# A change to a kernel

A Trainium2 kernel in raw Bass. Each change is traced through the code before it is run; then its result is given, and at the end why.

## The inputs

From the reference program:

~~~python
kernel_name = 'mk_seq_preln_d1_jaxref_r8_e4fd31'
_drawn_inputs = setup_inputs
def setup_inputs(seed: int=0):
    np.random.seed(seed)
    _w = jnp.asarray
    def _L0_attn_setup():
        import jax, jax.numpy as jnp
        import numpy as np
        HIDDEN = 256
        NUM_HEADS = 16
        HEAD_DIM = 128
        WINDOW = 128
        ROPE_THETA = 10000.0
        B, L = (1, 512)
        def _apply_rotary(x, cos, sin):
            d2 = x.shape[-1] // 2
            x1, x2 = (x[..., :d2], x[..., d2:])
            return jnp.concatenate([x1 * cos - x2 * sin, x2 * cos + x1 * sin], axis=-1)
        key = jax.random.key(seed)
        k0, k1, k2, k3, k4 = jax.random.split(key, 5)
        s = 1.0 / np.sqrt(HIDDEN)
        return {'hidden_states': jax.random.normal(k0, (B, L, HIDDEN), dtype=jnp.float32), 'wq': jax.random.normal(k1, (HIDDEN, NUM_HEADS * HEAD_DIM), dtype=jnp.float32) * s, 'wk': jax.random.normal(k2, (HIDDEN, NUM_HEADS * HEAD_DIM), dtype=jnp.float32) * s, 'wv': jax.random.normal(k3, (HIDDEN, NUM_HEADS * HEAD_DIM), dtype=jnp.float32) * s, 'wo': jax.random.normal(k4, (NUM_HEADS * HEAD_DIM, HIDDEN), dtype=jnp.float32) * s}
    _L0_attn_in = _L0_attn_setup()
    def _L0_ffn_setup():
        import jax, jax.numpy as jnp
        import numpy as np
        EPS = 1e-08
        def _bit_quant(w):
            scale = jnp.maximum(jnp.mean(jnp.abs(w)), EPS)
            w_ternary = jnp.clip(jnp.round(w / scale), -1.0, 1.0)
            return w + jax.lax.stop_gradient(w_ternary - w)
        key = jax.random.key(seed)
        k = jax.random.split(key, 5)
        emb, dff = (256, 1024)
        B, S = (4, 256)
        x = jax.random.normal(k[0], (B, S, emb), dtype=jnp.float32)
        w1 = jax.random.normal(k[1], (dff, emb), dtype=jnp.float32) * 0.02
        b1 = jax.random.normal(k[2], (dff,), dtype=jnp.float32) * 0.02
        w2 = jax.random.normal(k[3], (emb, dff), dtype=jnp.float32) * 0.02
        b2 = jax.random.normal(k[4], (emb,), dtype=jnp.float32) * 0.02
        return {'x': x, 'w1': w1, 'b1': b1, 'w2': w2, 'b2': b2}
    _L0_ffn_in = _L0_ffn_setup()
    _d = {'L0_attn_hidden_states': _L0_attn_in['hidden_states'], 'L0_attn_wq': _L0_attn_in['wq'], 'L0_attn_wk': _L0_attn_in['wk'], 'L0_attn_wv': _L0_attn_in['wv'], 'L0_attn_wo': _L0_attn_in['wo'], 'L0_ffn_w1': _L0_ffn_in['w1'], 'L0_ffn_b1': _L0_ffn_in['b1'], 'L0_ffn_w2': _L0_ffn_in['w2'], 'L0_ffn_b2': _L0_ffn_in['b2']}
    _x0 = _d['L0_attn_hidden_states']
    _d['L0_attn_hidden_states'] = jax.random.normal(jax.random.fold_in(jax.random.key(seed), 1), (1, 1024, 256), dtype=_x0.dtype)
    del _x0
    return _d
def setup_inputs(seed=0):
    import zlib
    import numpy as np
    out = dict(_drawn_inputs(seed))
    spreads = {}
    factors = {'L0_ffn_b1': 42.62, 'L0_ffn_b2': 64.0}
    for name, (base, spread) in spreads.items():
        noise = np.random.default_rng([zlib.crc32(name.encode()), seed]).standard_normal(out[name].shape)
        drawn = base * np.exp(spread * noise) if base else spread * noise
        out[name] = jnp.asarray(drawn.astype(out[name].dtype))
    for name, factor in factors.items():
        out[name] = (out[name] * factor).astype(out[name].dtype)
    return out
~~~

## The kernel

This version passes the check below.

~~~python
from contextlib import ExitStack
import concourse.bass as bass
from concourse import mybir
P = 128
ALU = mybir.AluOpType
ACT = mybir.ActivationFunctionType
AX = mybir.AxisListType
F32 = mybir.dt.float32
F32R = mybir.dt.float32r
BIG = 3.4028234663852886e38
def preln_block_kernel(nc, x, wq, wk, wv, wo, w1t, b1, w2t, b2, cos_t, sin_t, in_prev, mask_t, ident, out):
    T, D = x.shape
    HD = P
    HEADS = wq.shape[1] // HD
    PAIRS = HEADS // 2
    NT = T // P
    KD = D // P
    F = w1t.shape[1]
    NF = F // P
    HALF = T // 2
    SCALE = float(HD) ** -0.5
    EPS_LN = 1e-5
    EPS_Q = 1e-8
    NW = D * F
    CHUNKS = 4 * HEADS
    STEPS = 4 * HEADS
    assert T == 1024 and D == 256 and F == 1024
    with ExitStack() as ctx:
        def sb(name, shape, dt=F32):
            return ctx.enter_context(nc.sbuf_tensor(name, shape, dt))
        def bank(name):
            return ctx.enter_context(nc.psum_tensor(name, [P, 512], F32))
        def sem(name):
            return ctx.enter_context(nc.semaphore(name))
        xres = sb("xres", [P, NT, D])
        xnorm = sb("xnorm", [P, NT, D])
        xT_hi = sb("xT_hi", [P, KD, T], F32R)
        xT_lo = sb("xT_lo", [P, KD, T], F32R)
        qk_raw = [sb(f"qk_raw{a}", [P, 2, KD, HD]) for a in range(2)]
        qk_hi = [sb(f"qk_hi{a}", [P, 2, KD, HD], F32R) for a in range(2)]
        qk_lo = [sb(f"qk_lo{a}", [P, 2, KD, HD], F32R) for a in range(2)]
        v_raw = sb("v_raw", [P, KD, 2 * HD])
        v_hi = sb("v_hi", [P, KD, 2 * HD], F32R)
        v_lo = sb("v_lo", [P, KD, 2 * HD], F32R)
        o_raw = sb("o_raw", [P, 2, D])
        o_hi = [sb(f"o_hi{i}", [P, 2, D], F32R) for i in range(2)]
        o_lo = [sb(f"o_lo{i}", [P, 2, D], F32R) for i in range(2)]
        turn = [sb(f"turn{i}", [P, 512]) for i in range(4)]
        by_sin = [sb(f"by_sin{i}", [P, 512]) for i in range(2)]
        swapped = [sb(f"swapped{i}", [P, 512]) for i in range(2)]
        cos_sb = sb("cos_sb", [P, T])
        sin_sb = sb("sin_sb", [P, T])
        in_prev_sb = sb("in_prev_sb", [P, P], mybir.dt.int32)
        mask_sb = sb("mask_sb", [P, 2, P])
        nothing = sb("nothing", [P, P])
        no_prev = sb("no_prev", [P, P])
        ident_sb = sb("ident_sb", [P, P])
        probs = [sb(f"probs{i}", [P, 2, P]) for i in range(2)]
        negmax = sb("negmax", [P, 2, 2])
        rowsum = sb("rowsum", [P, 2, 2])
        rinv = sb("rinv", [P, 2, 2])
        probsT = sb("probsT", [P, 2, 2, P])
        v_sb = sb("v_sb", [P, NT, 2 * HD])
        gT_hi = sb("gT_hi", [P, NF, T], F32R)
        gT_lo = sb("gT_lo", [P, NF, T], F32R)
        def rot_hi(head, w):
            return gT_hi[:, 2 * (head % 2) + w]
        def rot_lo(head, w):
            return gT_lo[:, 2 * (head % 2) + w]
        def oT_hi(head):
            return gT_hi[:, 4 + head % 4]
        def oT_lo(head):
            return gT_lo[:, 4 + head % 4]
        w1_raw = sb("w1_raw", [P, KD * F])
        w2_raw = sb("w2_raw", [P, NF * D])
        w1_sb = sb("w1_sb", [P, KD, F], F32R)
        w2_sb = sb("w2_sb", [P, NF, D], F32R)
        b1_sb = sb("b1_sb", [P, NF])
        b2_sb = sb("b2_sb", [P, D])
        stats = sb("stats", [P, NT, 6])
        mv = sb("mv", [P, NT, 2])
        rstd = sb("rstd", [P, NT])
        var_eps = sb("var_eps", [P, NT])
        minus_half = sb("minus_half", [P, NT])
        mean_ones = sb("mean_ones", [P, P])
        abs_sum = sb("abs_sum", [P, 2, 4])
        mean_abs = sb("mean_abs", [P, 2])
        thr = sb("thr", [P, 2, 2])
        final = xnorm
        PR = [bank(f"PR{i}") for i in range(2)]
        SC = [bank(f"SC{i}") for i in range(2)]
        PT = bank("PT")
        OT = bank("OT")
        VO = [bank(f"VO{i}") for i in range(2)]
        x_in = [sem(f"x_in{i}") for i in range(4)]
        sin_in = [sem(f"sin_in{i}") for i in range(2)]
        cos_in = [sem(f"cos_in{i}") for i in range(2)]
        mask_in = sem("mask_in")
        ident_in = sem("ident_in")
        bias_in = sem("bias_in")
        w12_in = sem("w12_in")
        qk_in = [sem(f"qk_in{a}") for a in range(2)]
        v_in = sem("v_in")
        o_in = sem("o_in")
        swap_in = [sem(f"swap_in{i}") for i in range(2)]
        consts_set = sem("consts_set")
        nothing_set = sem("nothing_set")
        no_prev_set = sem("no_prev_set")
        bn_done = sem("bn_done")
        aggr_done = sem("aggr_done")
        var_ready = sem("var_ready")
        rstd_ready = sem("rstd_ready")
        xn_ready = sem("xn_ready")
        xt_ready = sem("xt_ready")
        xt_hi_done = sem("xt_hi_done")
        xt_lo_done = sem("xt_lo_done")
        qkhi_done = sem("qkhi_done")
        qklo_done = sem("qklo_done")
        vhi_done = sem("vhi_done")
        vlo_done = sem("vlo_done")
        ohi_done = sem("ohi_done")
        olo_done = sem("olo_done")
        proj_done = sem("proj_done")
        cos_done = sem("cos_done")
        sin_done = sem("sin_done")
        rot_done = sem("rot_done")
        rothi_done = sem("rothi_done")
        rotlo_done = sem("rotlo_done")
        scores_done = sem("scores_done")
        merged = sem("merged")
        negmax_done = sem("negmax_done")
        exp_done = sem("exp_done")
        rinv_done = sem("rinv_done")
        scaled = sem("scaled")
        pt_done = sem("pt_done")
        pt_masked = sem("pt_masked")
        pv_done = sem("pv_done")
        othi_done = sem("othi_done")
        otlo_done = sem("otlo_done")
        v_done = sem("v_done")
        v_copied = sem("v_copied")
        wo_done = sem("wo_done")
        wo_added = sem("wo_added")
        abs_done = sem("abs_done")
        mean_done = sem("mean_done")
        mean_read = sem("mean_read")
        thr_done = sem("thr_done")
        below_done = sem("below_done")
        tern_done = sem("tern_done")
        h_done = sem("h_done")
        gelu_done = sem("gelu_done")
        ghi_done = [sem("ghi_dve"), sem("ghi_act")]
        glo_done = sem("glo_done")
        b2_added = sem("b2_added")
        y_done = sem("y_done")
        fin_done = sem("fin_done")
        out_done = sem("out_done")
        LP = STEPS - 8
        def step(n):
            if n < LP:
                return n // 4, n % 4
            s = n - LP
            return 2 * PAIRS - 2 + s // 2 % 2, 2 * (s // 4) + s % 2
        def chunk(m):
            if m < LP:
                return m // 4, m % 4
            s = m - LP
            return 2 * PAIRS - 2 + s // 2 % 2, 2 * (s // 4) + s % 2
        step_of = {step(n): n for n in range(STEPS)}
        chunk_of = {chunk(m): m for m in range(CHUNKS)}
        def fills(n):
            if n >= LP:
                e = 4 * PAIRS
                return ((("v", e - 3),), (("v", e - 2),), (("v", e - 1),), (("o", e - 8),), (("o", e - 7),),
                        (("o", e - 4), ("o", e - 3)), (("o", e - 6),), (("o", e - 5),))[n - LP]
            if n < 2:
                return (("v", n + 2),)
            p, s = n // 8, n % 8
            if s == 7:
                return (("v", 4 * p + 4),)
            if s < 3:
                return (("v", 4 * p + s + 1),) if p > 0 else ()
            return (("o", 4 * p + s - 7),) if p > 0 else ()
        in_banks = [("v", 0), ("v", 1)] + [f for n in range(STEPS) for f in fills(n)]
        in_banks += [("o", 4 * PAIRS - 2), ("o", 4 * PAIRS - 1)]
        o_at = {i: at for at, i in enumerate(i for kind, i in in_banks if kind == "o")}
        def before_in_bank(kind, i):
            at = in_banks.index((kind, i))
            earlier = [f for f in in_banks[:at] if f[1] % 2 == i % 2]
            return earlier[-1] if earlier else None
        def half_of(c):
            return slice((c // 2) * HALF, (c // 2 + 1) * HALF)
        MEANS_AT = 20
        BELOW_AT = 25
        PIECES = 8
        def piece(k, i):
            w = (w1_raw, w2_raw)[k][:] if i is None else (w1_raw, w2_raw)[k][:, i * 512:(i + 1) * 512]
            d = (w1_sb, w2_sb)[k][:].rearrange("p a b -> p (a b)")[:, i * 512:(i + 1) * 512]
            return w, d
        hb = [PR[0], PR[1], SC[0], SC[1]]
        yb = [VO[0], VO[1], SC[0], SC[1], VO[0], VO[1], PT, OT]
        xt_banks = {(0, 0): SC, (0, 1): SC, (1, 0): PR, (1, 1): [PT, OT]}
        block = ctx.enter_context(nc.Block())
        @block.sync
        def _(sp):
            xv = x.rearrange("(t p) d -> p t d", p=P)
            ov = out.rearrange("(t p) d -> p t d", p=P)
            def load_head(head):
                a = head % 2
                for w, src in ((0, wq), (1, wk)):
                    s = src.rearrange("(k p) n -> p k n", p=P)
                    sp.dma_start(qk_raw[a][:, w], s[:, :, head * HD:(head + 1) * HD]).then_inc(qk_in[a], 16)
            def load_v(pair):
                s = wv.rearrange("(k p) n -> p k n", p=P)
                sp.dma_start(v_raw[:], s[:, :, pair * 2 * HD:(pair + 1) * 2 * HD]).then_inc(v_in, 16)
            def load_o(pair):
                s = wo[pair * 2 * HD:(pair + 1) * 2 * HD, :].rearrange("(a p) n -> p a n", p=P)
                sp.dma_start(o_raw[:], s).then_inc(o_in, 16)
            def load_table(half, table):
                hs = slice(half * HALF, (half + 1) * HALF)
                if table is cos_sb:
                    sp.dma_start(cos_sb[:, hs], cos_t[:, hs]).then_inc(cos_in[half], 16)
                else:
                    for to, fr in ((0, HD // 2), (HD // 2, 0)):
                        sp.dma_start(sin_sb[to:to + HD // 2, hs], sin_t[fr:fr + HD // 2, hs]).then_inc(sin_in[half], 16)
            def load_w12(i):
                if i < 4:
                    fs = slice(i * F // 4, (i + 1) * F // 4)
                    sp.dma_start(w1_raw[:].rearrange("p (k f) -> p k f", k=KD)[:, :, fs],
                                 w1t.rearrange("(k p) f -> p k f", p=P)[:, :, fs]).then_inc(w12_in, 16)
                else:
                    fs = slice((i - 4) * NF // 4, (i - 3) * NF // 4)
                    sp.dma_start(w2_raw[:].rearrange("p (f n) -> p f n", f=NF)[:, fs],
                                 w2t.rearrange("(f p) n -> p f n", p=P)[:, fs]).then_inc(w12_in, 16)
            def swap(m):
                sp.wait_ge(sin_done, m + 1)
                for to, fr in ((0, HD // 2), (HD // 2, 0)):
                    sp.dma_start(swapped[m % 2][to:to + HD // 2, :],
                                 by_sin[m % 2][fr:fr + HD // 2, :]).then_inc(swap_in[m % 2], 16)
            for i in range(2):
                sp.dma_start(xres[:, 2 * i:2 * i + 2], xv[:, 2 * i:2 * i + 2]).then_inc(x_in[i], 16)
            load_head(0)
            sp.dma_start(ident_sb[:], ident).then_inc(ident_in, 16)
            for i in range(2, 4):
                sp.dma_start(xres[:, 2 * i:2 * i + 2], xv[:, 2 * i:2 * i + 2]).then_inc(x_in[i], 16)
            load_table(0, sin_sb)
            load_v(0)
            load_table(0, cos_sb)
            load_table(1, sin_sb)
            load_table(1, cos_sb)
            load_head(1)
            swap(0)
            sp.dma_start(in_prev_sb[:], in_prev).then_inc(mask_in, 16)
            sp.dma_start(mask_sb[:].rearrange("p b q -> p (b q)"), mask_t).then_inc(mask_in, 16)
            swap(1)
            swap(2)
            sp.wait_ge(qklo_done, 1)
            load_head(2)
            swap(3)
            sp.wait_ge(vlo_done, 1)
            load_v(1)
            sp.wait_ge(qklo_done, 2)
            load_head(3)
            load_o(0)
            for n in range(STEPS - 4):
                p, s = n // 8, n % 8
                swap(n + 4)
                if 1 <= n <= 8:
                    load_w12(n - 1)
                if n == 10:
                    sp.dma_start(b1_sb[:], b1).then_inc(bias_in, 16)
                    sp.dma_start(b2_sb[:], b2.rearrange("(a d) -> a d", a=1).broadcast_to([P, D])).then_inc(bias_in, 16)
                if s == 3 and p < PAIRS - 2:
                    sp.wait_ge(qklo_done, 2 * p + 3)
                    load_head(2 * p + 4)
                if s == 7 and p < PAIRS - 2:
                    sp.wait_ge(qklo_done, 2 * p + 4)
                    load_head(2 * p + 5)
                if s == 5 and p < PAIRS - 2:
                    sp.wait_ge(vlo_done, p + 2)
                    load_v(p + 2)
                if s == 1 and p > 0:
                    sp.wait_ge(olo_done, p)
                    load_o(p)
            pieces = [(0, 2), (2, 4), (4, 6), (6, 7), (7, 8)]
            for t0, t1 in pieces:
                sp.wait_ge(fin_done, t1)
                sp.dma_start(ov[:, t0:t1], final[:, t0:t1]).then_inc(out_done, 16)
            sp.wait_ge(out_done, 16 * len(pieces))
        @block.tensor
        def _(pe):
            mm = nc.tensor.matmul
            def transpose_x(ln, half):
                banks = xt_banks[ln, half]
                if ln == 0 and half == 1:
                    pe.wait_ge(xt_lo_done, 2)
                if ln == 1 and half == 0:
                    pe.wait_ge(cos_done, CHUNKS)
                if ln == 1 and half == 1:
                    pe.wait_ge(pt_masked, STEPS)
                    pe.wait_ge(otlo_done, STEPS)
                for t in range(4):
                    pe.wait_ge(xn_ready, ln * NT + half * 4 + t + 1)
                    for kd in range(KD):
                        tr = nc.tensor.transpose(banks[kd][:, t * P:(t + 1) * P],
                                                 xnorm[:, half * 4 + t, kd * P:(kd + 1) * P], ident_sb[:])
                        if t == 3:
                            tr.then_inc(xt_ready, 1)
            def keep_warm(bank, products):
                for _ in range(products):
                    mm(bank[:, 0:P], mean_ones[:], mean_ones[:], start=True, stop=True)
            def bank_free(kind, i):
                user = before_in_bank(kind, i)
                if user is not None:
                    pe.wait_ge(*((v_copied, user[1] + 1) if user[0] == "v" else (wo_added, o_at[user[1]] + 1)))
            def project(m, split=None):
                head, c = chunk(m)
                a = head % 2
                if c == 0:
                    pe.wait_ge(qklo_done, head + 1)
                if m >= 2:
                    pe.wait_ge(cos_done, m - 1)
                n = 0
                for kd in range(KD):
                    if split is not None:
                        pe.wait_ge(xt_lo_done, split + kd + 1)
                    for wt, xt in ((qk_lo[a], xT_hi), (qk_hi[a], xT_lo), (qk_hi[a], xT_hi)):
                        last = mm(PR[m % 2][:], wt[:, c % 2, kd], xt[:, kd, half_of(c)],
                                  start=(n == 0), stop=(n == 3 * KD - 1))
                        n += 1
                last.then_inc(proj_done, 1)
            def project_v(v):
                p, c = v // 4, v % 4
                if c == 0:
                    pe.wait_ge(vlo_done, p + 1)
                bank_free("v", v)
                for i in range(2):
                    t = 2 * c + i
                    n = 0
                    for kd in range(KD):
                        for xt, wt in ((xT_hi, v_lo), (xT_lo, v_hi), (xT_hi, v_hi)):
                            last = mm(VO[v % 2][:, i * 256:(i + 1) * 256], xt[:, kd, t * P:(t + 1) * P], wt[:, kd],
                                      start=(n == 0), stop=(n == 3 * KD - 1))
                            n += 1
                last.then_inc(v_done, 1)
            def project_out(w):
                p, c = w // 4, w % 4
                if c == 0:
                    pe.wait_ge(olo_done, p + 1)
                pe.wait_ge(otlo_done, max(step_of[2 * p, c], step_of[2 * p + 1, c]) + 1)
                bank_free("o", w)
                for i in range(2):
                    t = 2 * c + i
                    n = 0
                    for a in range(2):
                        head = 2 * p + a
                        for ot, wt in ((oT_hi(head), o_lo[p % 2]), (oT_lo(head), o_hi[p % 2]), (oT_hi(head), o_hi[p % 2])):
                            last = mm(VO[w % 2][:, i * 256:(i + 1) * 256], ot[:, t * P:(t + 1) * P], wt[:, a],
                                      start=(n == 0), stop=(n == 5))
                            n += 1
                last.then_inc(wo_done, 1)
            def scores(n):
                head, j = step(n)
                if j % 2 == 0:
                    pe.wait_ge(rotlo_done, chunk_of[head, j + 1] + 1)
                if n >= 2:
                    pe.wait_ge(exp_done, 2 * n - 2)
                for i in range(2):
                    t = 2 * j + i
                    k0 = max(t - 1, 0)
                    o0 = i * 256 + (k0 - t + 1) * P
                    terms = ((rot_lo(head, 0), rot_hi(head, 1)), (rot_hi(head, 0), rot_lo(head, 1)),
                             (rot_hi(head, 0), rot_hi(head, 1)))
                    for p_, (q, k) in enumerate(terms):
                        last = mm(SC[n % 2][:, o0:(i + 1) * 256], q[:, t * P:(t + 1) * P], k[:, k0 * P:(t + 1) * P],
                                  start=(p_ == 0), stop=(p_ == 2))
                last.then_inc(scores_done, 1)
            def transpose_probs(n):
                pe.wait_ge(scaled, n + 1)
                if n > 0:
                    pe.wait_ge(pt_masked, n)
                if n == MEANS_AT:
                    pe.wait_ge(mean_read, 2)
                for i in range(2):
                    last = nc.tensor.transpose(PT[:, i * P:(i + 1) * P], probs[n % 2][:, i], ident_sb[:])
                last.then_inc(pt_done, 1)
            def weigh_v(n):
                head, j = step(n)
                a = head % 2
                pe.wait_ge(pt_masked, n + 1)
                pe.wait_ge(v_copied, 4 * (head // 2) + j + 1)
                if n > 0:
                    pe.wait_ge(otlo_done, n)
                for i in range(2):
                    t = 2 * j + i
                    b0 = 1 if t == 0 else 0
                    for b in range(b0, 2):
                        last = mm(OT[:, i * P:(i + 1) * P], v_sb[:, t - 1 + b, a * HD:(a + 1) * HD],
                                  probsT[:, i, b], start=(b == b0), stop=(b == 1))
                last.then_inc(pv_done, 1)
            def means_of_abs():
                pe.wait_ge(abs_done, 8)
                pe.wait_ge(pt_masked, MEANS_AT - 1)
                mm(PT[:, 256:264], mean_ones[:], abs_sum[:].rearrange("p k i -> p (k i)"),
                   start=True, stop=True).then_inc(mean_done, 1)
            def fill(n):
                for kind, i in fills(n):
                    (project_v if kind == "v" else project_out)(i)
            def ffn1(k):
                half, f = k // NF, k % NF
                if k == 0:
                    pe.wait_ge(tern_done, 4)
                if k in (2, 3):
                    pe.wait_ge(exp_done, 2 * STEPS)
                if k >= 4:
                    pe.wait_ge(glo_done, k - 3)
                if k in (10, 11):
                    pe.wait_ge(fin_done, k - 7)
                for kd in range(KD):
                    if f == 0:
                        pe.wait_ge(xt_lo_done, (2 + half) * KD + kd + 1)
                    for p_, xt in enumerate((xT_lo, xT_hi)):
                        last = mm(hb[k % 4][:], w1_sb[:, kd, f * P:(f + 1) * P],
                                  xt[:, kd, half * HALF:(half + 1) * HALF],
                                  start=(kd == 0 and p_ == 0), stop=(kd == KD - 1 and p_ == 1))
                last.then_inc(h_done, 1)
            def ffn2(g):
                tiles = (2 * g, 2 * g + 1)
                if g == 0:
                    pe.wait_ge(tern_done, 8)
                    pe.wait_ge(wo_added, 4 * PAIRS)
                if g == 2:
                    pe.wait_ge(fin_done, 2)
                if g == 3:
                    pe.wait_ge(xt_lo_done, 4 * KD)
                for f in range(NF):
                    if g % 2 == 0 or f == NF - 1:
                        pe.wait_ge(glo_done, (g // 2) * NF + f + 1)
                    for t in tiles:
                        for p_, gt in enumerate((gT_lo, gT_hi)):
                            last = mm(yb[t][:, 0:256], gt[:, f, t * P:(t + 1) * P], w2_sb[:, f],
                                      start=(f == 0 and p_ == 0), stop=(f == NF - 1 and p_ == 1))
                        if f == NF - 1:
                            last.then_inc(y_done, 1)
            pe.wait_ge(consts_set, 1)
            keep_warm(VO[0], 13)
            pe.wait_ge(ident_in, 16)
            transpose_x(0, 0)
            keep_warm(VO[0], 7)
            project(0, 0)
            project(1)
            project_v(0)
            project_v(1)
            transpose_x(0, 1)
            project(2, KD)
            project(3)
            for n in range(STEPS):
                scores(n)
                if n == MEANS_AT:
                    means_of_abs()
                if n > 0:
                    transpose_probs(n - 1)
                if n + 4 < CHUNKS:
                    project(n + 4)
                fill(n)
                if n == STEPS - 1:
                    transpose_x(1, 0)
                if n > 0:
                    weigh_v(n - 1)
            ffn1(0)
            ffn1(1)
            transpose_probs(STEPS - 1)
            ffn1(2)
            weigh_v(STEPS - 1)
            ffn1(3)
            project_out(4 * PAIRS - 2)
            ffn1(4)
            project_out(4 * PAIRS - 1)
            for k in range(5, NF):
                ffn1(k)
            ffn2(0)
            transpose_x(1, 1)
            ffn2(1)
            for k in range(NF, 2 * NF):
                ffn1(k)
            ffn2(2)
            ffn2(3)
        @block.scalar
        def _(act):
            copy = nc.scalar.copy
            def xt_hi(ln, half):
                banks = xt_banks[ln, half]
                for kd in range(KD):
                    act.wait_ge(xt_ready, ln * 4 + half * 2 + kd + 1)
                    copy(xT_hi[:, kd, half * HALF:(half + 1) * HALF], banks[kd][:]).then_inc(xt_hi_done, 1)
            def qkhi(head):
                a = head % 2
                act.wait_ge(qk_in[a], 32 * (head // 2 + 1))
                if head >= 2:
                    act.wait_ge(proj_done, 4 * (head - 1))
                copy(qk_hi[a][:], qk_raw[a][:]).then_inc(qkhi_done, 1)
            def vhi(pair):
                act.wait_ge(v_in, 16 * (pair + 1))
                if pair > 0:
                    act.wait_ge(v_done, 4 * pair)
                copy(v_hi[:], v_raw[:]).then_inc(vhi_done, 1)
            def ohi(pair):
                act.wait_ge(o_in, 16 * (pair + 1))
                if pair > 1:
                    act.wait_ge(wo_done, 4 * (pair - 1))
                copy(o_hi[pair % 2][:], o_raw[:]).then_inc(ohi_done, 1)
            def rothi(m):
                head, c = chunk(m)
                act.wait_ge(rot_done, m + 1)
                copy(rot_hi(head, c % 2)[:, half_of(c)], turn[m % 4][:]).then_inc(rothi_done, 1)
            def exps(n):
                act.wait_ge(negmax_done, n + 1)
                for i in range(2):
                    nc.scalar.activation(probs[n % 2][:, i], SC[n % 2][:, i * 256 + P:(i + 1) * 256], ACT.Exp,
                                         bias=negmax[:, n % 2, i:i + 1],
                                         accum_out=rowsum[:, n % 2, i:i + 1]).then_inc(exp_done, 1)
            def scale_probs(n):
                act.wait_ge(rinv_done, n + 1)
                for i in range(2):
                    last = nc.scalar.activation(probs[n % 2][:, i], probs[n % 2][:, i], ACT.Copy,
                                                scale=rinv[:, n % 2, i:i + 1])
                last.then_inc(scaled, 1)
            def copy_v(v):
                c = v % 4
                act.wait_ge(v_done, v + 1)
                copy(v_sb[:, 2 * c:2 * c + 2], VO[v % 2][:].rearrange("p (t n) -> p t n", t=2)).then_inc(v_copied, 1)
            def ot_hi(n):
                head, j = step(n)
                act.wait_ge(pv_done, n + 1)
                copy(oT_hi(head)[:, 2 * j * P:(2 * j + 2) * P], OT[:, 0:256]).then_inc(othi_done, 1)
            def abs_sums(i):
                act.wait_ge(w12_in, 16 * 8)
                raw, dest = piece(i // 4, i % 4)
                nc.scalar.activation(dest, raw, ACT.Abs,
                                     accum_out=abs_sum[:, i // 4, i % 4:i % 4 + 1]).then_inc(abs_done, 1)
            def gelu(k):
                act.wait_ge(h_done, k + 1)
                nc.scalar.activation(hb[k % 4][:], hb[k % 4][:], ACT.Gelu,
                                     bias=b1_sb[:, k % NF:k % NF + 1]).then_inc(gelu_done, 1)
            def ghi(k):
                hs = slice((k // NF) * HALF, (k // NF + 1) * HALF)
                act.wait_ge(gelu_done, k + 1)
                copy(gT_hi[:, k % NF, hs], hb[k % 4][:]).then_inc(ghi_done[1], 1)
            nc.scalar.preload_act_table(ACT.Exp)
            qkhi(0)
            xt_hi(0, 0)
            vhi(0)
            copy_v(0)
            xt_hi(0, 1)
            copy_v(1)
            rothi(0)
            qkhi(1)
            rothi(1)
            rothi(2)
            for n in range(STEPS):
                p, s = n // 8, n % 8
                if n >= 2:
                    ot_hi(n - 2)
                exps(n)
                if n == STEPS - 1:
                    xt_hi(1, 0)
                    ot_hi(n - 1)
                    nc.scalar.preload_act_table(ACT.Gelu)
                if n > 0:
                    for kind, i in fills(n - 1):
                        if kind == "v":
                            copy_v(i)
                scale_probs(n)
                if n + 3 < CHUNKS:
                    rothi(n + 3)
                if s == 1 and p < PAIRS - 1:
                    qkhi(2 * p + 2)
                if s == 3 and p < PAIRS - 1:
                    vhi(p + 1)
                if s == (4 if p == PAIRS - 2 else 5) and p < PAIRS - 1:
                    qkhi(2 * p + 3)
                if s == 7 and p < PAIRS - 1:
                    ohi(p)
                if s == 2 and p == PAIRS - 1:
                    ohi(p)
                if 10 <= n < 18:
                    abs_sums(n - 10)
            act.wait_ge(bias_in, 32)
            for k in range(2 * NF):
                gelu(k)
                if k == 1:
                    ot_hi(STEPS - 1)
                if k % 2 == 1:
                    ghi(k)
                if k == NF - 1:
                    xt_hi(1, 1)
        @block.vector
        def _(dve):
            tt = nc.vector.tensor_tensor
            def tile_stats(ln, t):
                if ln == 0:
                    dve.wait_ge(x_in[t // 2], 16)
                else:
                    dve.wait_ge(wo_added, max(o_at[4 * PAIRS - 8 + t // 2], o_at[4 * PAIRS - 4 + t // 2]) + 1)
                nc.vector.bn_stats(stats[:, t], xres[:, t]).then_inc(bn_done, 1)
            def moments(ln, half):
                hs = slice(half * 4, half * 4 + 4)
                for t in range(half * 4, half * 4 + 4):
                    dve.wait_ge(bn_done, ln * NT + t + 1)
                    nc.vector.bn_aggr(mv[:, t], stats[:, t]).then_inc(aggr_done, 1)
                dve.wait_ge(aggr_done, ln * NT + half * 4 + 4)
                nc.vector.tensor_scalar(var_eps[:, hs], mv[:, hs, 1], EPS_LN, None, ALU.add).then_inc(var_ready, 1)
            def normalise(ln, half):
                dve.wait_ge(rstd_ready, 2 * ln + half + 1)
                for t in range(half * 4, half * 4 + 4):
                    nc.vector.tensor_scalar(xnorm[:, t], xres[:, t], mv[:, t, 0:1], rstd[:, t:t + 1],
                                            ALU.subtract, ALU.mult).then_inc(xn_ready, 1)
            def xt_lo(ln, half):
                banks = xt_banks[ln, half]
                hs = slice(half * HALF, (half + 1) * HALF)
                for kd in range(KD):
                    dve.wait_ge(xt_hi_done, ln * 4 + half * 2 + kd + 1)
                    tt(xT_lo[:, kd, hs], banks[kd][:], xT_hi[:, kd, hs].bitcast(F32),
                       ALU.subtract).then_inc(xt_lo_done, 1)
            def times_table(dest, m, table):
                c = chunk(m)[1]
                if c % 2 == 0:
                    return nc.vector.scalar_tensor_tensor(dest[:], PR[m % 2][:], SCALE, table[:, half_of(c)],
                                                          ALU.mult, ALU.mult)
                return tt(dest[:], PR[m % 2][:], table[:, half_of(c)], ALU.mult)
            def times_sin(m):
                dve.wait_ge(proj_done, m + 1)
                if m >= 2:
                    dve.wait_ge(rot_done, m - 1)
                times_table(by_sin[m % 2], m, sin_sb).then_inc(sin_done, 1)
            def times_cos(m):
                if m >= 4:
                    dve.wait_ge(rotlo_done, m - 3)
                times_table(turn[m % 4], m, cos_sb).then_inc(cos_done, 1)
            def rotate(m):
                dve.wait_ge(swap_in[m % 2], 32 * (m // 2 + 1))
                dve.wait_ge(cos_done, m + 1)
                tt(turn[m % 4][:], turn[m % 4][:], swapped[m % 2][:], ALU.add).then_inc(rot_done, 1)
            def rotlo(m):
                head, c = chunk(m)
                dve.wait_ge(rothi_done, m + 1)
                tt(rot_lo(head, c % 2)[:, half_of(c)], turn[m % 4][:], rot_hi(head, c % 2)[:, half_of(c)].bitcast(F32),
                   ALU.subtract).then_inc(rotlo_done, 1)
            def merge(n):
                j = step(n)[1]
                dve.wait_ge(scores_done, n + 1)
                sc = SC[n % 2][:].rearrange("p (i b k) -> p i b k", i=2, b=2)
                if j == 0:
                    tt(sc[:, 0, 1], sc[:, 0, 1], no_prev[:], ALU.add)
                    nc.vector.copy_predicated(sc[:, 1, 1], in_prev_sb[:], sc[:, 1, 0]).then_inc(merged, 1)
                else:
                    nc.vector.copy_predicated(sc[:, :, 1], in_prev_sb[:].unsqueeze(1).broadcast_to([P, 2, P]),
                                              sc[:, :, 0]).then_inc(merged, 1)
                dve.wait_ge(merged, n + 1)
                nc.vector.tensor_reduce(negmax[:, n % 2], sc[:, :, 1], AX.X, ALU.max,
                                        negate=True).then_inc(negmax_done, 1)
            def inverse_sum(n):
                dve.wait_ge(exp_done, 2 * n + 2)
                nc.vector.reciprocal(rinv[:, n % 2], rowsum[:, n % 2]).then_inc(rinv_done, 1)
            def mask_pt(n):
                dve.wait_ge(pt_done, n + 1)
                if n > 0:
                    dve.wait_ge(pv_done, n)
                tt(probsT[:], PT[:, 0:256].rearrange("p (i q) -> p i q", i=2).unsqueeze(2).broadcast_to([P, 2, 2, P]),
                   mask_sb[:].unsqueeze(1).broadcast_to([P, 2, 2, P]), ALU.mult).then_inc(pt_masked, 1)
            def ot_lo(n):
                head, j = step(n)
                dve.wait_ge(othi_done, n + 1)
                ts = slice(2 * j * P, (2 * j + 2) * P)
                tt(oT_lo(head)[:, ts], OT[:, 0:256], oT_hi(head)[:, ts].bitcast(F32), ALU.subtract).then_inc(otlo_done, 1)
            def add_out(w):
                c = w % 4
                dve.wait_ge(wo_done, o_at[w] + 1)
                ts = slice(2 * c, 2 * c + 2)
                tt(xres[:, ts], VO[w % 2][:].rearrange("p (t d) -> p t d", t=2), xres[:, ts], ALU.add).then_inc(wo_added, 1)
            def mean_sums():
                dve.wait_ge(mean_done, 1)
                for k in range(2):
                    nc.vector.tensor_reduce(mean_abs[:, k:k + 1], PT[:, 256 + 4 * k:260 + 4 * k], AX.X,
                                            ALU.add).then_inc(mean_read, 1)
            def thresholds():
                dve.wait_ge(mean_read, 2)
                nc.vector.tensor_scalar(thr[:, :, 0], mean_abs[:], EPS_Q, 0.5, ALU.max, ALU.mult)
                nc.vector.tensor_scalar(thr[:, :, 1], mean_abs[:], EPS_Q, -0.5, ALU.max, ALU.mult).then_inc(thr_done, 1)
            def ternary(i):
                raw, dest = piece(i // 4, i % 4)
                dve.wait_ge(below_done, i + 1)
                if i == 0:
                    dve.wait_ge(thr_done, 1)
                nc.vector.scalar_tensor_tensor(dest, raw, thr[:, i // 4, 0:1], dest.bitcast(F32), ALU.is_gt,
                                               ALU.subtract).then_inc(tern_done, 1)
            def ghi(k):
                hs = slice((k // NF) * HALF, (k // NF + 1) * HALF)
                dve.wait_ge(gelu_done, k + 1)
                nc.vector.tensor_copy(gT_hi[:, k % NF, hs], hb[k % 4][:]).then_inc(ghi_done[0], 1)
            def glo(k):
                hs = slice((k // NF) * HALF, (k // NF + 1) * HALF)
                dve.wait_ge(ghi_done[k % 2], k // 2 + 1)
                tt(gT_lo[:, k % NF, hs], hb[k % 4][:], gT_hi[:, k % NF, hs].bitcast(F32),
                   ALU.subtract).then_inc(glo_done, 1)
            def finish(t):
                dve.wait_ge(b2_added, t + 1)
                dve.wait_ge(y_done, t + 1)
                tt(final[:, t], yb[t][:, 0:256], xres[:, t], ALU.add).then_inc(fin_done, 1)
            nc.vector.memset(mean_ones[:], 1.0 / NW)
            nc.vector.memset(minus_half[:], -0.5).then_inc(consts_set, 1)
            for t in range(4):
                tile_stats(0, t)
            moments(0, 0)
            normalise(0, 0)
            tile_stats(0, 4)
            tile_stats(0, 5)
            xt_lo(0, 0)
            tile_stats(0, 6)
            tile_stats(0, 7)
            moments(0, 1)
            dve.wait_ge(sin_in[0], 32)
            times_sin(0)
            dve.wait_ge(cos_in[0], 16)
            times_cos(0)
            normalise(0, 1)
            times_sin(1)
            times_cos(1)
            rotate(0)
            xt_lo(0, 1)
            rotlo(0)
            rotate(1)
            dve.wait_ge(sin_in[1], 32)
            times_sin(2)
            rotlo(1)
            dve.wait_ge(cos_in[1], 16)
            times_cos(2)
            dve.wait_ge(nothing_set, 1)
            dve.wait_ge(mask_in, 32)
            nc.vector.copy_predicated(no_prev[:], in_prev_sb[:], nothing[:]).then_inc(no_prev_set, 1)
            times_sin(3)
            times_cos(3)
            dve.wait_ge(no_prev_set, 1)
            for n in range(STEPS):
                if n == STEPS - 2:
                    add_out(4 * PAIRS - 3)
                    tile_stats(1, 2)
                    tile_stats(1, 3)
                if n == STEPS - 1:
                    ot_lo(n - 2)
                    normalise(1, 0)
                merge(n)
                if n > 0:
                    mask_pt(n - 1)
                if n == MEANS_AT:
                    mean_sums()
                if 1 < n < STEPS - 1:
                    ot_lo(n - 2)
                if n == STEPS - 2:
                    moments(1, 0)
                if n + 4 < CHUNKS:
                    times_sin(n + 4)
                if n >= LP + 4:
                    for kind, w in fills(n - 1):
                        if kind == "o" and w != 4 * PAIRS - 3 and w != 4 * PAIRS - 4:
                            add_out(w)
                inverse_sum(n)
                if n + 4 < CHUNKS:
                    times_cos(n + 4)
                if 0 < n < LP + 4:
                    for kind, w in fills(n - 1):
                        if kind == "o":
                            add_out(w)
                if n == STEPS - 3:
                    add_out(4 * PAIRS - 4)
                    tile_stats(1, 0)
                    tile_stats(1, 1)
                if n == MEANS_AT:
                    thresholds()
                i = (n - BELOW_AT - 1) // 2
                if n > BELOW_AT and (n - BELOW_AT) % 2 == 1 and i < PIECES:
                    ternary(i)
            xt_lo(1, 0)
            add_out(4 * PAIRS - 5)
            ot_lo(STEPS - 2)
            mask_pt(STEPS - 1)
            ghi(0)
            glo(0)
            ot_lo(STEPS - 1)
            glo(1)
            add_out(4 * PAIRS - 2)
            tile_stats(1, 4)
            tile_stats(1, 5)
            ghi(2)
            glo(2)
            add_out(4 * PAIRS - 1)
            tile_stats(1, 6)
            tile_stats(1, 7)
            moments(1, 1)
            glo(3)
            ghi(4)
            glo(4)
            normalise(1, 1)
            glo(5)
            ghi(6)
            glo(6)
            glo(7)
            xt_lo(1, 1)
            for t in range(4):
                finish(t)
            for k in range(NF, 2 * NF, 2):
                ghi(k)
                glo(k)
                glo(k + 1)
            for t in range(4, NT):
                finish(t)
        @block.gpsimd
        def _(pool):
            tt = nc.gpsimd.tensor_tensor
            def rsqrt(ln, half):
                hs = slice(half * 4, half * 4 + 4)
                pool.wait_ge(var_ready, 2 * ln + half + 1)
                tt(rstd[:, hs], var_eps[:, hs], minus_half[:, hs], ALU.pow).then_inc(rstd_ready, 1)
            def qklo(head):
                a = head % 2
                pool.wait_ge(qkhi_done, head + 1)
                tt(qk_lo[a][:], qk_raw[a][:], qk_hi[a][:].bitcast(F32), ALU.subtract).then_inc(qklo_done, 1)
            def vlo(pair):
                pool.wait_ge(vhi_done, pair + 1)
                tt(v_lo[:], v_raw[:], v_hi[:].bitcast(F32), ALU.subtract).then_inc(vlo_done, 1)
            def olo(pair):
                pool.wait_ge(ohi_done, pair + 1)
                tt(o_lo[pair % 2][:], o_raw[:], o_hi[pair % 2][:].bitcast(F32), ALU.subtract).then_inc(olo_done, 1)
            def rotate(m):
                pool.wait_ge(swap_in[m % 2], 32 * (m // 2 + 1))
                pool.wait_ge(cos_done, m + 1)
                tt(turn[m % 4][:], turn[m % 4][:], swapped[m % 2][:], ALU.add).then_inc(rot_done, 1)
            def rotlo(m):
                head, c = chunk(m)
                pool.wait_ge(rothi_done, m + 1)
                tt(rot_lo(head, c % 2)[:, half_of(c)], turn[m % 4][:], rot_hi(head, c % 2)[:, half_of(c)].bitcast(F32),
                   ALU.subtract).then_inc(rotlo_done, 1)
            def below(i):
                raw, dest = piece(i // 4, i % 4)
                if i == 0:
                    pool.wait_ge(thr_done, 1)
                nc.gpsimd.tensor_scalar(dest, raw, thr[:, i // 4, 1:2], None, ALU.is_lt).then_inc(below_done, 1)
            nc.gpsimd.memset(nothing[:], -BIG)
            nc.gpsimd.memset(no_prev[:], 0.0).then_inc(nothing_set, 1)
            pool.wait_ge(consts_set, 1)
            rsqrt(0, 0)
            pool.wait_ge(xn_ready, 4)
            qklo(0)
            rsqrt(0, 1)
            vlo(0)
            pool.wait_ge(rot_done, 2)
            rotate(2)
            qklo(1)
            pool.wait_ge(rotlo_done, 2)
            for n in range(STEPS - 2):
                p, s = n // 8, n % 8
                rotlo(n + 2)
                if n + 3 < CHUNKS:
                    rotate(n + 3)
                if s == 2 and p < PAIRS - 1:
                    qklo(2 * p + 2)
                if s == 4 and p < PAIRS - 1:
                    vlo(p + 1)
                if s == (5 if p == PAIRS - 2 else 6) and p < PAIRS - 1:
                    qklo(2 * p + 3)
                if s == 0 and p > 0:
                    olo(p - 1)
                if s == 3 and p == PAIRS - 1:
                    olo(p)
                if n >= BELOW_AT and (n - BELOW_AT) % 2 == 0 and (n - BELOW_AT) // 2 < PIECES:
                    below((n - BELOW_AT) // 2)
            rsqrt(1, 0)
            pool.wait_ge(bias_in, 32)
            for half in range(2):
                if half == 1:
                    rsqrt(1, 1)
                pool.wait_ge(xn_ready, NT + 4 * half + 4)
                for t in range(4 * half, 4 * half + 4):
                    tt(xres[:, t], xres[:, t], b2_sb[:], ALU.add).then_inc(b2_added, 1)
def tables(T, HD):
    import numpy as np
    inv_freq = (np.float32(1.0) / np.power(np.float32(10000.0), np.arange(0, HD, 2, dtype=np.float32) / np.float32(HD))).astype(np.float32)
    freqs = np.arange(T, dtype=np.float32)[:, None] * inv_freq[None, :]
    c, s = np.cos(freqs).astype(np.float32).T, np.sin(freqs).astype(np.float32).T
    q = np.arange(HD)[:, None]
    k = np.arange(HD)[None, :]
    prev = k > q
    mask_t = np.concatenate([prev.T, ~prev.T], 1)
    return {"cos_t": np.concatenate([c, c], 0), "sin_t": np.concatenate([-s, s], 0),
            "in_prev": prev.astype(np.int32), "mask_t": mask_t.astype(np.float32), "ident": np.eye(HD, dtype=np.float32)}
def kernel(L0_attn_hidden_states, L0_attn_wq, L0_attn_wk, L0_attn_wv, L0_attn_wo, L0_ffn_w1, L0_ffn_b1, L0_ffn_w2,
           L0_ffn_b2):
    import numpy as np
    import concourse.bacc as bacc
    from concourse.bass_utils import run_bass_kernel_spmd as run
    x = np.asarray(L0_attn_hidden_states)
    arrays = {"x": x[0], "wq": L0_attn_wq, "wk": L0_attn_wk, "wv": L0_attn_wv, "wo": L0_attn_wo,
              "w1t": np.asarray(L0_ffn_w1).T, "b1": np.asarray(L0_ffn_b1).reshape(-1, P).T, "w2t": np.asarray(L0_ffn_w2).T, "b2": L0_ffn_b2,
              **tables(x.shape[1], P)}
    arrays = {k: np.ascontiguousarray(v) for k, v in arrays.items()}
    nc = bacc.Bacc("TRN2", target_bir_lowering=False, num_devices=1)
    args = {k: nc.dram_tensor(f"in_{k}", v.shape, mybir.dt.from_np(v.dtype), kind="ExternalInput").ap()
            for k, v in arrays.items()}
    out = nc.dram_tensor("out_y", x[0].shape, F32, kind="ExternalOutput").ap()
    preln_block_kernel(nc, out=out, **args)
    r = run(nc, [{f"in_{k}": v for k, v in arrays.items()}], core_ids=[0])
    return r.results[0]["out_y"].reshape(x.shape)
~~~

## The check

Each version is built for the chip and then run in the instruction-level simulator with its race detector on. The run must end, and the outputs must be finite and agree with the reference within bounds. A version can fail by a data race, a semaphore race, a deadlock, NaN or inf, wrong values, a read of memory that it has not written, or a refusal by the build. The simulator fills memory that was never written with NaN and refuses most reads of bytes that still belong to an earlier tile.

## Change 1, to the kernel above

~~~diff
--- before.py
+++ after.py
@@ -60,7 +60,11 @@
         rowsum = sb("rowsum", [P, 2, 2])
         rinv = sb("rinv", [P, 2, 2])
         probsT = sb("probsT", [P, 2, 2, P])
-        v_sb = sb("v_sb", [P, NT, 2 * HD])
+        both_hi = sb("both_hi", [P, 2 * P], F32R)
+        both_lo = sb("both_lo", [P, 2 * P], F32R)
+        v_odd = sb("v_odd", [P, NT // 2, 2 * HD])
+        v_even_hi = sb("v_even_hi", [P, NT // 2, 2 * HD], F32R)
+        v_even_lo = sb("v_even_lo", [P, NT // 2, 2 * HD], F32R)
         gT_hi = sb("gT_hi", [P, NF, T], F32R)
         gT_lo = sb("gT_lo", [P, NF, T], F32R)
         def rot_hi(head, w):
@@ -139,6 +143,9 @@
         otlo_done = sem("otlo_done")
         v_done = sem("v_done")
         v_copied = sem("v_copied")
+        v_split = sem("v_split")
+        both_hi_done = sem("both_hi_done")
+        both_lo_done = sem("both_lo_done")
         wo_done = sem("wo_done")
         wo_added = sem("wo_added")
         abs_done = sem("abs_done")
@@ -312,7 +319,7 @@
             def bank_free(kind, i):
                 user = before_in_bank(kind, i)
                 if user is not None:
-                    pe.wait_ge(*((v_copied, user[1] + 1) if user[0] == "v" else (wo_added, o_at[user[1]] + 1)))
+                    pe.wait_ge(*((v_split, user[1] + 1) if user[0] == "v" else (wo_added, o_at[user[1]] + 1)))
             def project(m, split=None):
                 head, c = chunk(m)
                 a = head % 2
@@ -387,16 +394,18 @@
             def weigh_v(n):
                 head, j = step(n)
                 a = head % 2
-                pe.wait_ge(pt_masked, n + 1)
-                pe.wait_ge(v_copied, 4 * (head // 2) + j + 1)
+                hs = slice(a * HD, (a + 1) * HD)
+                pe.wait_ge(v_split, 4 * (head // 2) + j + 1)
                 if n > 0:
                     pe.wait_ge(otlo_done, n)
-                for i in range(2):
-                    t = 2 * j + i
-                    b0 = 1 if t == 0 else 0
-                    for b in range(b0, 2):
-                        last = mm(OT[:, i * P:(i + 1) * P], v_sb[:, t - 1 + b, a * HD:(a + 1) * HD],
-                                  probsT[:, i, b], start=(b == b0), stop=(b == 1))
+                pe.wait_ge(both_hi_done, n + 1)
+                mm(OT[:, 0:256], v_even_hi[:, j, hs], both_hi[:], start=True, stop=False)
+                mm(OT[:, 0:256], v_even_lo[:, j, hs], both_hi[:], start=False, stop=False)
+                if j > 0:
+                    mm(OT[:, 0:P], v_odd[:, j - 1, hs], probsT[:, 0, 0], start=False, stop=False)
+                mm(OT[:, P:256], v_odd[:, j, hs], probsT[:, 1, 1], start=False, stop=False)
+                pe.wait_ge(both_lo_done, n + 1)
+                last = mm(OT[:, 0:256], v_even_hi[:, j, hs], both_lo[:], start=False, stop=True)
                 last.then_inc(pv_done, 1)
             def means_of_abs():
                 pe.wait_ge(abs_done, 8)
@@ -528,7 +537,11 @@
             def copy_v(v):
                 c = v % 4
                 act.wait_ge(v_done, v + 1)
-                copy(v_sb[:, 2 * c:2 * c + 2], VO[v % 2][:].rearrange("p (t n) -> p t n", t=2)).then_inc(v_copied, 1)
+                copy(v_even_hi[:, c], VO[v % 2][:, 0:256])
+                copy(v_odd[:, c], VO[v % 2][:, 256:512]).then_inc(v_copied, 1)
+            def pt_hi(n):
+                act.wait_ge(pt_masked, n + 1)
+                copy(both_hi[:], probsT[:].rearrange("p i b q -> p (i b q)")[:, P:3 * P]).then_inc(both_hi_done, 1)
             def ot_hi(n):
                 head, j = step(n)
                 act.wait_ge(pv_done, n + 1)
@@ -564,9 +577,12 @@
                 exps(n)
                 if n == STEPS - 1:
                     xt_hi(1, 0)
+                    pt_hi(n - 1)
                     ot_hi(n - 1)
                     nc.scalar.preload_act_table(ACT.Gelu)
                 if n > 0:
+                    if n < STEPS - 1:
+                        pt_hi(n - 1)
                     for kind, i in fills(n - 1):
                         if kind == "v":
                             copy_v(i)
@@ -589,6 +605,7 @@
             for k in range(2 * NF):
                 gelu(k)
                 if k == 1:
+                    pt_hi(STEPS - 1)
                     ot_hi(STEPS - 1)
                 if k % 2 == 1:
                     ghi(k)
@@ -678,6 +695,10 @@
                 dve.wait_ge(wo_done, o_at[w] + 1)
                 ts = slice(2 * c, 2 * c + 2)
                 tt(xres[:, ts], VO[w % 2][:].rearrange("p (t d) -> p t d", t=2), xres[:, ts], ALU.add).then_inc(wo_added, 1)
+            def v_low(v):
+                c = v % 4
+                dve.wait_ge(v_copied, v + 1)
+                tt(v_even_lo[:, c], VO[v % 2][:, 0:256], v_even_hi[:, c].bitcast(F32), ALU.subtract).then_inc(v_split, 1)
             def mean_sums():
                 dve.wait_ge(mean_done, 1)
                 for k in range(2):
@@ -729,6 +750,8 @@
             rotate(0)
             xt_lo(0, 1)
             rotlo(0)
+            v_low(0)
+            v_low(1)
             rotate(1)
             dve.wait_ge(sin_in[1], 32)
             times_sin(2)
@@ -769,8 +792,7 @@
                     times_cos(n + 4)
                 if 0 < n < LP + 4:
                     for kind, w in fills(n - 1):
-                        if kind == "o":
-                            add_out(w)
+                        (add_out if kind == "o" else v_low)(w)
                 if n == STEPS - 3:
                     add_out(4 * PAIRS - 4)
                     tile_stats(1, 0)
@@ -840,6 +862,10 @@
                 pool.wait_ge(rothi_done, m + 1)
                 tt(rot_lo(head, c % 2)[:, half_of(c)], turn[m % 4][:], rot_hi(head, c % 2)[:, half_of(c)].bitcast(F32),
                    ALU.subtract).then_inc(rotlo_done, 1)
+            def pt_lo(n):
+                pool.wait_ge(both_hi_done, n + 1)
+                tt(both_lo[:], probsT[:].rearrange("p i b q -> p (i b q)")[:, P:3 * P], both_hi[:].bitcast(F32),
+                   ALU.subtract).then_inc(both_lo_done, 1)
             def below(i):
                 raw, dest = piece(i // 4, i % 4)
                 if i == 0:
@@ -862,6 +888,8 @@
                 rotlo(n + 2)
                 if n + 3 < CHUNKS:
                     rotate(n + 3)
+                if n > 0:
+                    pt_lo(n - 1)
                 if s == 2 and p < PAIRS - 1:
                     qklo(2 * p + 2)
                 if s == 4 and p < PAIRS - 1:
@@ -874,7 +902,10 @@
                     olo(p)
                 if n >= BELOW_AT and (n - BELOW_AT) % 2 == 0 and (n - BELOW_AT) // 2 < PIECES:
                     below((n - BELOW_AT) // 2)
+            pt_lo(STEPS - 3)
             rsqrt(1, 0)
+            pt_lo(STEPS - 2)
+            pt_lo(STEPS - 1)
             pool.wait_ge(bias_in, 32)
             for half in range(2):
                 if half == 1:
~~~

### Trace

1. Hunks in order.
 - SBUF: `v_sb` goes; `both_hi`, `both_lo` [P,256] F32R, `v_odd` F32, `v_even_hi`/`v_even_lo` F32R [P,4,256] arrive.
 - Semaphores `v_split`, `both_hi_done`, `both_lo_done` are added.
 - `bank_free` waits on `v_split` for a "v" user of VO.
 - `weigh_v` becomes four or five matmuls into OT, and its `pt_masked` and `v_copied` waits go.
 - ACT: `copy_v` splits into two copies; `pt_hi` is new, with three call sites.
 - DVE: `v_low` is new, called twice in the prologue and from the fills loop.
 - Pool: `pt_lo` is new, called in the loop and three times after it.

2. Space. Running totals in bytes per partition: xres to xT_lo 32768; qk 12288 gives 45056; v 6144 gives 51200; o 10240 gives 61440; turn, by_sin, swapped 16384 gives 77824; tables 8192 gives 86016; in_prev to ident 3072 gives 89088; probs 2048, negmax/rowsum/rinv 48, probsT 2048 give 93232; old v_sb 8192 gives 101424; gT 65536 gives 166960; w1/w2 32768 gives 199728; biases, stats, constants 1976 gives 201704. The change adds 2048 + 4096 + 8192 − 8192 = 6144, so 207848. The Trainium skill's SBUF page gives about 208 KiB usable after the descriptor scratch. It fits by about 5,000, more than padding of the small tensors takes.

3. Does the slice pick the right blocks? `probsT` flattens as (i,b,q): 0:P is i0b0, P:2P is i0b1, 2P:3P is i1b0, 3P:4P is i1b1. `[:, P:3 * P]` is i0b1 and i1b0. The old code used value tile t−1+b: for i=0, b=1 that is 2j; for i=1, b=0 also 2j. Both use the even tile, and their outputs are OT columns 0:P and P:256, in the same order. The odd terms are i0b0 with tile 2j−1 (`v_odd[:, j - 1]`, skipped at j=0) and i1b1 with tile 2j+1 (`v_odd[:, j]`). `project_v` puts tile 2c in VO columns 0:256 and 2c+1 in 256:512, which matches `copy_v`.

4. Accumulation flags. The first matmul has `start=True` over columns 0:256 on all partitions, so it overwrites and sets bits on them. The `start=False` matmuls on 0:P, P:256 and 0:256 all add. The PSUM page's rule is first_mm once per bank and quadrant group; here one group is open in OT. The old form opened two groups one after the other; the new one opens one. Operand pairs are F32R with F32R, or F32 with F32. The missing term is lo×lo only, small.

5. Removed waits in `weigh_v`. The direct reads of `probsT` need mask_pt(n): `pe.wait_ge(both_hi_done, n + 1)` is incremented by ACT after its own `act.wait_ge(pt_masked, n + 1)`, so the order carries through. `v_odd` is covered by `v_split`, whose instruction waited on `v_copied`.

6. The first copy in `copy_v` has no increment. Can `v_low` read `v_even_hi` early? ACT is strict FIFO in the skill's TensorE page; the increment sits on the later copy in the same engine. The skill warns about a trailing nop and a same-engine dependent read, neither of which is this: both are engine copies, completing in queue order. No early read appears.

7. Reuse of single buffers. `mask_pt(n)` rewrites `probsT` after `pv_done` n. That increment is on the last matmul, which follows `both_lo_done` n, so ACT's and Pool's reads are over too. `pt_hi(n)` overwrites `both_hi` only after `pt_masked` n+1, hence after weigh_v(n−1) and pt_lo(n−1). `pt_lo(n)` overwrites `both_lo` after `both_hi_done` n+1, the same chain. Single buffering is sound.

8. Value buffers across pairs. Tile pair c=0 of the next pair is projected at n=8p+7, before weigh_v(8p+6); weighs through 8p+5 (j=1) are already issued, and `v_odd[0]` is last read at j=1. At n=8p+8, c=1 is replaced after weigh_v(8p+6), j=2. At 8p+9, c=2 comes after weigh_v(8p+7), j=3. Matmuls complete in program order, so `v_done` covers the readers. At the tail: v29, v30, v31 at n=56, 57, 58 follow weighs 54, 55 and 56 respectively; none of those tiles is still wanted by pair 6.

9. Counts of `v_split`. v_low(0), v_low(1) come in the prologue, then fills(n−1) for n from 1 to 59, that is fills 0 to 58; fills(58) is v31. All 32 arrive in order. Need at step 57: j=1, count 30, from v29 at fills(56), run in DVE trip 57; the weigh runs in PE trip 58. Step 61 needs 32, from fills(58) in DVE trip 59. No `o` is run twice: fills(59) onward belong to the other branch.

10. Prologue deadlock? v_low(1) needs `copy_v(1)`, which ACT issues before rothi(0); DVE's rotlo(0), ahead of v_low, already needed rothi(0). It closes.

11. Middle trip, n=20. PE: scores(20), means_of_abs, transpose_probs(19), project(24), fill, weigh_v(19). DVE: merge(20), mask_pt(19) needing weigh_v(18) from PE trip 19. ACT: ot_hi(18), exps(20), pt_hi(19). Pool trip 20: rotlo(22) needs rothi(22), ACT trip 19; rotate(23) needs times_cos(23), DVE trip 19; then pt_lo(19). Nothing there waits on weigh_v(19). v_low in DVE trip n waits on copy_v in ACT trip n, which follows pt_hi(n−1); mask_pt(n−1) is earlier in that DVE trip. The bank user that fill(n−1) waits for was added or split by DVE trip n−1. No cycle.

12. Last trips. The Pool loop ends at n=61 with pt_lo(60). Then pt_lo(61) needs ACT trip 62, which needs mask_pt(61), ahead of moments(1,0) in DVE trip 62. rsqrt(1,0) needs those moments; normalise(1,0) runs in trip 63. ACT trip 63: xt_hi(1,0), pt_hi(62), ot_hi(62); PE issues transpose_x(1,0) before weigh_v(62). xt_hi does not depend on weigh_v(62), so pt_hi(62) is reached.

13. pt_lo(63) needs pt_hi(63), placed after gelu(1). gelu(1) needs ffn1(1), issued before transpose_probs(63). mask_pt(63) precedes ghi(0) on DVE, and its pv_done 63 is met. weigh_v(63) follows ffn1(2), which needs only exp_done. Pool's b2 adds come after and nothing earlier needs them. Closed.

14. Banks. After `v_copied` DVE alone reads VO, and PE's next writer waits for `v_split` or `wo_added`. PE pausing mid-group in OT is harmless: ACT waits on `pv_done`, and DVE on `othi_done`. Pool touches only SBUF, subtracting from F32 views into F32R on its own partitions.

15. Semaphore ownership: ACT alone raises `both_hi_done` and `v_copied`, Pool `both_lo_done`, DVE `v_split`. Each count can be met one way.

16. Forecast: no fault survives. The riskiest new access is the overwrite of single-buffered `both_hi`, closed by `act.wait_ge(pt_masked, n + 1)` behind `dve.wait_ge(pv_done, n)`. Residual doubt lies in the mixed F32R and F32 accumulation group, on which the Trainium skill does not say more. A pass is expected.

Verdict before the run: it passes the check (chance of passing: 85 in 100).

### Result

The version passed the check. It also gave the right result on a Trainium2 chip.

## Why change 1 passed

A near version deadlocked:

~~~text
DeadlockException: Deadlock detected!
simulate(): machine quiescent with 27 timeline(s) still parked — deadlock:
  core 0 I-3009: parked on SemWait { wait: SyncWait { sync_type: semaphore, id: 155, ant_name: Some("both_hi_done"), wait_mode: sem_ge_imm, wait_value: Some(63), wait_reg: None }, receive_overhead_ns: 29 }
  core 0 I-344: parked on SemWait { wait: SyncWait { sync_type: semaphore, id: 172, ant_name: Some("fin_done"), wait_mode: sem_ge_imm, wait_value: Some(2), wait_reg: None }, receive_overhead_ns: 0 }
[cut]
~~~

From that version to this one:

~~~diff
--- before.py
+++ after.py
@@ -578,8 +578,10 @@
                 if n == STEPS - 1:
                     xt_hi(1, 0)
+                    pt_hi(n - 1)
                     ot_hi(n - 1)
                     nc.scalar.preload_act_table(ACT.Gelu)
                 if n > 0:
-                    pt_hi(n - 1)
+                    if n < STEPS - 1:
+                        pt_hi(n - 1)
                     for kind, i in fills(n - 1):
                         if kind == "v":
~~~

The weakest place is ACT's last loop trip, n = 63. In each earlier trip from n = 2 on, ACT copies OT two steps behind the trip, `ot_hi(n - 2)`, but in the last trip it also runs `ot_hi(n - 1)`, that is `ot_hi(62)`, which waits for `pv_done` 63. That count is raised by the last matmul of `weigh_v(62)`, behind `pe.wait_ge(both_hi_done, n + 1)`, a wait for 63. Only `pt_hi(62)` on ACT supplies that increment. So `pt_hi(n - 1)` has to stand before `ot_hi(n - 1)` in ACT's program, and the line in the `STEPS - 1` branch puts it there. `if n < STEPS - 1:` keeps the call below from running it twice.

The near version called `pt_hi(62)` only after that branch. ACT then waited in `ot_hi(62)` on PE, and PE in `weigh_v(62)` on ACT. Its message agrees: I-3009 is parked on `both_hi_done` with `wait_value: Some(63)`. I-344, parked on `fin_done` 2, is likely the output queue starved downstream.

`pt_hi(62)` itself needs `mask_pt(62)`, whose `pt_done` 63 comes from `transpose_probs(62)`, issued before `weigh_v(62)`, so no new cycle forms.

The rule comes from the code, with the skill's statement that ScalarE's queue is strict FIFO: an engine cannot reach an increment placed behind its own unmet wait.

The trace in hindsight. The forecast was right. Step 12 decided it: it listed "xt_hi(1,0), pt_hi(62), ot_hi(62)" in that order, the order the near version lacked, though it did not spell out that the reverse order deadlocks. The recount confirms 207848 bytes, about 5,000 spare, and `v_split` counts of 30 at step 57 and 32 at step 61. Step 6's claim that the two copies finish in queue order is an inference from the FIFO statement. The simulator run and the right result on a chip agree with it and with the mixed F32R and F32 group in OT, the doubt left open in step 16. No step rested on left-out lines.

To carry over. When a new stage is put between a producer and a consumer in a software-pipelined kernel, check the peeled last trip separately: where an engine catches up a step early, its new increment must precede its own wait on the result.
